# A change to a kernel

A Trainium2 kernel in raw Bass. Each change is traced through the code before it is run; then its result is given, and at the end why.

## The inputs

From the reference program:

~~~python
kernel_name = 'mk_decoder_preln_d2_seqx_r4_38a69a'
~~~

The reference program's inputs, by name, type and shape:

~~~text
x: float32 [8, 256, 256]
ctx_768: float32 [8, 256, 192]
L0_attn_Wq: float32 [4, 256, 256]
L0_attn_bq: float32 [4, 256]
L0_attn_Wk: float32 [4, 256, 256]
L0_attn_bk: float32 [4, 256]
L0_attn_Wv: float32 [4, 256, 256]
L0_attn_bv: float32 [4, 256]
L0_attn_Wo: float32 [4, 256, 256]
L0_attn_bo: float32 [4, 256]
L0_attn_W1: float32 [4, 256, 1024]
L0_attn_b1: float32 [4, 1024]
L0_attn_W2: float32 [4, 1024, 256]
L0_attn_b2: float32 [4, 256]
L0_attn_g1: float32 [4, 256]
L0_attn_be1: float32 [4, 256]
L0_attn_g2: float32 [4, 256]
L0_attn_be2: float32 [4, 256]
L0_attn_gf: float32 [256]
L0_attn_bef: float32 [256]
L0_xattn_Wv: float32 [128, 256]
L0_xattn_bv: float32 [128]
L0_xattn_Wt: float32 [128, 192]
L0_xattn_bt: float32 [128]
L0_ffn_gate_w: float32 [256, 8]
L0_ffn_w0: float32 [256, 256]
L0_ffn_b0: float32 [256]
L0_ffn_w1: float32 [256, 256]
L0_ffn_b1: float32 [256]
L1_attn_in_proj_w: float32 [1024, 256]
L1_attn_in_proj_b: float32 [1024]
L1_attn_conv_w: float32 [512, 1, 4]
L1_attn_conv_b: float32 [512]
L1_attn_x_proj_w: float32 [96, 512]
L1_attn_dt_proj_w: float32 [512, 64]
L1_attn_dt_proj_b: float32 [512]
L1_attn_out_proj_w: float32 [256, 512]
L1_attn_out_proj_b: float32 [256]
L1_attn_A_log: float32 [512, 16]
L1_attn_D: float32 [512]
L1_xattn_Wq: float32 [256, 512]
L1_xattn_Wk: float32 [192, 512]
L1_xattn_Wv: float32 [192, 512]
L1_xattn_Wo: float32 [512, 256]
L1_xattn_bo: float32 [256]
L1_ffn_Wr: float32 [256, 8]
L1_ffn_br: float32 [8]
L1_ffn_W1: float32 [8, 256, 1024]
L1_ffn_b1: float32 [8, 1024]
L1_ffn_W2: float32 [8, 1024, 256]
L1_ffn_b2: float32 [8, 256]
~~~

## The kernel

This version passes the check below. Parts that the changes do not touch are left out, as marked.

~~~python
import numpy as np
import concourse.bass as bass
from concourse import mybir
from contextlib import ExitStack
F32 = mybir.dt.float32
BF16 = mybir.dt.bfloat16
I32 = mybir.dt.int32
I16 = mybir.dt.int16
ALU = mybir.AluOpType
ACT = mybir.ActivationFunctionType
AX = mybir.AxisListType.X
P = 128
B, S, D = 8, 256, 256
N = B * S
NT = N // P
KC = D // P
PAIRS = B // 2
TT = 4
W = TT * P
L, H, HD, FF = 4, 16, 16, 1024
FM = FF // P
VA = 32
LN_EPS, ATT_EPS = 1e-5, 1e-6
HX, CT, E0 = 128, 192, 8
DI, NS, DTR, KCONV = 512, 16, 64, 4
BC = 2 * NS
IC = DI // P
NG = 2
UNITS = NS // NG * IC
QH, QD = 8, 64
QI = QH * QD
QC = QI // P
NE, EF, CAP = 8, 1024, N * 2 // 8
# ... lines 34 to 47 left out
LAST_SLOTS = (9, 12, 15, 18, 21, 24, 27, 30)
HEAD = "AAAAAAVVAAVVVVVAA"
HEAD_A, HEAD_V = HEAD.count("A"), HEAD.count("V")
LATE, LATE_X = 10, 2
C_ID, C_TRI, C_STRICT, C_ONES, C_BD = 0, 128, 256, 384, 512
# ... lines 53 to 73 left out
class Steps:
    def __init__(self, eng, sem):
        self.eng, self.sem, self.base, self.n = eng, sem, 0, 0
# ... lines 77 to 91 left out
    def passed(self, count):
        self.eng.wait_ge(self.sem, count)
# ... lines 94 to 118 left out
    body(PAIRS - 1, PAIRS - 2, None)
    body(None, PAIRS - 1, None)
def begun(p, q):
    if p is not None:
# ... lines 123 to 130 stand in the diff
    def __call__(self, *shape, rows=P):
        n = int(np.prod(shape))
        part = self.tile[0:rows, self.at:self.at + n]
# ... lines 134 to 139 left out
def decoder(nc, t, out):
    ctx = ExitStack()
    def sem(name):
        return ctx.enter_context(nc.semaphore(name))
    ts = bass.ts
# ... lines 145 to 147 left out
    xst = keep(NT, D)
    hst = keep(NT, D)
    const = keep(C_ALL)
    stats, mv, ve, rstd = keep(TT, 6), keep(TT, 2), keep(TT), keep(TT)
    lgall = keep(NT, 8)
    ident, tri = const[:, C_ID:C_ID + P], const[:, C_TRI:C_TRI + P]
    strict, ones = const[:, C_STRICT:C_STRICT + P], const[:, C_ONES:C_ONES + P]
# ... lines 155 to 180 left out
    w_in, w_xp, w_dt, w_out = a(KC, 2 * DI), a(IC, DTR + BC), a(DI), a(IC, D)
# ... lines 182 to 189 left out
    r_pair, r_r = rows2[:, 4 * D:6 * D], rows2[:, 6 * D:6 * D + NE]
# ... lines 191 to 193 left out
    last_kT, last_vv = a(QC, W), a(TT, QI)
# ... lines 195 to 203 left out
        first = 0 if p is None else PAIRS - 2
# ... lines 205 to 209 left out
    zs, xs, dt, dtx = a(IC, W), a(IC, W), a(IC, W), a(IC, W)
# ... lines 211 to 226 left out
    pexp, pT = [a(2, S) for _ in range(2)], [a(4, P) for _ in range(2)]
    at2, at2T = a(QI), a(QC, P)
# ... lines 229 to 237 left out
    above, level = a(NT, NE, NE), a(NT, NE, NE)
    cnt, sel, top = a(NT, NE), a(NT, NE), [a(NT, NE) for _ in range(2)]
    picked, before, rank = a(NT, NE), a(NT, NE), a(NT, NE)
    lt, rk, base, over = ([a(NT) for _ in range(2)] for _ in range(4))
    tags = [a(NT, 2) for _ in range(2)]
    gate = [one[:, :, 1] for one in tags]
    gexp = a(NT)
    into = [a(NT).bitcast(I32) for _ in range(2)]
    slot_tags, slot_rows = [a(TT, 2) for _ in range(2)], [a(TT).bitcast(I32) for _ in range(2)]
    weights_at = a.at
    w1e, w2e = [a(KC, EF) for _ in range(2)], [a(EF // P, D) for _ in range(2)]
    b1e, b2e = [a(EF // P) for _ in range(2)], [a(D) for _ in range(2)]
    xg, xgT, gTe, ye = [a(TT, D) for _ in range(2)], a(KC, W), a(EF // P, W), [a(TT, D) for _ in range(2)]
    assert a.at <= ARENA, a.at
    rows_to = nc.dram_tensor("rows_to_experts", (NE * CAP, D), F32, kind="Internal").ap()
    bc_rows = nc.dram_tensor("bc_rows", (BC, W), F32, kind="Internal").ap()
    tags_to = nc.dram_tensor("tags_to_experts", (NE * CAP, 2), F32, kind="Internal").ap()
    pa = [ctx.enter_context(nc.psum_tensor(f"pa{i}", [P, 512], F32)) for i in range(4)]
    pt = [ctx.enter_context(nc.psum_tensor(f"pt{i}", [P, 512], F32)) for i in range(2)]
    po = [ctx.enter_context(nc.psum_tensor(f"po{i}", [P, 512], F32)) for i in range(2)]
    bank_head, bank_score, bank_tr, bank_av = pt[0], pt[1], po[0], po[1]
    x_banks, z_banks = (pt[0], pa[0], pa[1], pa[2]), (pa[0], pa[2], pt[0], pt[1])
# ... lines 260 to 267 stand in the diff
    const_in, x_in = sem("const_in"), [sem(f"x_in{p}") for p in range(PAIRS)]
    qkv_w_in, wo_in, w1_in, w2_in = sem("qkv_w_in"), sem("wo_in"), sem("w1_in"), sem("w2_in")
    bvo_in, ln1_in, ln2_in = sem("bvo_in"), sem("ln1_in"), sem("ln2_in")
    dve_step, pool_step, act_step = sem("dve_step"), sem("pool_step"), sem("act_step")
# ... lines 272 to 289 left out
    late_done, late_out, tail_tr = sem("late_done"), sem("late_out"), sem("tail_tr")
    v2_done, v2_out = sem("v2_done"), sem("v2_out")
    proj_added = sem("proj_added")
    in_done, in_out, conv_ready, xs_ready, xp_done, xp_out = (
        sem(n) for n in ("in_done", "in_out", "conv_ready", "xs_ready", "xp_done", "xp_out"))
    dtp_done, soft_ready, dt_ready, bc_kept = (sem(n) for n in ("dtp_done", "soft_ready", "dt_ready", "bc_kept"))
    rows_in, starts_ready = [sem(f"rows_in{j}") for j in range(2)], sem("starts_ready")
    da_ready, scan_done, hc_ready, ysum_done, yg_ready, proj_done = (
        sem(n) for n in ("da_ready", "scan_done", "hc_ready", "ysum_done", "yg_ready", "proj_done"))
    s2_done, nm_ready, pexp_ready = (sem(n) for n in ("s2_done", "nm_ready", "pexp_ready"))
    pT_done, pT_out, av2_done, at2_ready, wo2_done = (sem(n) for n in ("pT_done", "pT_out", "av2_done", "at2_ready", "wo2_done"))
    route_done, wo2_out = sem("route_done"), sem("wo2_out")
# ... lines 302 to 305 left out
    logits_ready, sel_ready, rank_done, lt_ready, gexp_ready, places_ready = (
        sem(n) for n in ("logits_ready", "sel_ready", "rank_done", "lt_ready", "gexp_ready", "places_ready"))
# ... lines 308 to 325 left out
    def _(sp):
# ... lines 327 to 330 left out
        def layer_weights(l, first):
# ... lines 332 to 341 left out
            sp.dma_start(vecs[:, V_BV:V_G1, :], t["rows"][l, V_BV:V_G1].partition_broadcast(P)).then_inc(bvo_in, 16)
# ... lines 343 to 345 left out
            sp.dma_start(vecs[:, V_G1:V_B2, :], t["rows"][l, V_G1:V_B2].partition_broadcast(P)).then_inc(ln1_in, 16)
# ... lines 347 to 353 left out
            sp.dma_start(vecs[:, V_B2:, :], t["rows"][l, V_B2:].partition_broadcast(P)).then_inc(ln2_in, 16)
# ... lines 355 to 420 left out
        sp.wait_ge(scattered, 16 * 2 * NT)
        for j in range(2):
            expert_rows(j, j)
        sp.wait_ge(tags_sent, 16 * 2 * NT)
# ... lines 425 to 432 left out
    def _(pool):
# ... lines 434 to 503 left out
        def send_rows(first, end, places):
# ... lines 505 to 507 left out
            for i in range(first, end):
                if places == 1:
                    pool.wait_ge(av2_done, 16 * (PAIRS - 1) + i + 5)
                for k in range(2):
                    nc.gpsimd.indirect_dma_start(
                        out=rows_to, out_offset=bass.IndirectOffsetOnAxis(ap=into[k][:, i:i + 1], axis=0), in_=hst[:, i, :], in_offset=None,
                        bounds_check=NE * CAP - 1, oob_is_err=False).then_inc(scattered, 16)
# ... lines 515 to 542 left out
        for i in range(NT):
            for k in range(2):
                nc.gpsimd.indirect_dma_start(
                    out=tags_to, out_offset=bass.IndirectOffsetOnAxis(ap=into[k][:, i:i + 1], axis=0), in_=tags[k][:, i, :], in_offset=None,
                    bounds_check=NE * CAP - 1, oob_is_err=False).then_inc(tags_sent, 16)
# ... lines 548 to 558 left out
        for j in range(2):
            pool.wait_ge(ye_added[j], 16 * TT * (NE // 2))
    @block.scalar
    def _(act):
        def layer(n, attn, ffn, end, after):
            m = n - 1
            def input_evacuated(n, k):
                act.wait_ge(ht_done, 2 * n + k + 1)
                nc.scalar.copy(hT[:, k, :], po[k][:, :]).then_inc(ht_out, 1)
# ... lines 568 to 576 left out
            if ffn:
                for s in range(2):
                    act.wait_ge(ytr_done, 2 * m + s + 1)
                    nc.scalar.copy(yT[:, :, s * S:(s + 1) * S], pt[s][:, :].rearrange("p (k t) -> p k t", k=KC)).then_inc(ytr_out, 1)
# ... lines 581 to 584 left out
            for half in range(2):
                if ffn:
                    for i in range(FM // 2 * half, FM // 2 * (half + 1)):
                        act.wait_ge(up_done, FM * m + i + 1)
                        nc.scalar.activation(gT[:, i, :], pa[(i + 2) % 4][:, :], ACT.Gelu, bias=b1[:, i:i + 1]).then_inc(gelu_ready, 1)
                if attn and half == 0:
                    for c in range(KC):
                        act.wait_ge(den_done, 2 * n + c + 1)
                        nc.scalar.activation(rden[:, c, :], pt[c][:, :], ACT.Copy, bias=ATT_EPS).then_inc(den_out, 1)
            def scores_copied(s):
# ... lines 595 to 597 left out
                for g in range(4):
                    act.wait_ge(sc_done, 4 * (BLOCKS * n + block) + g + 1)
                    nc.scalar.copy(scm[:, (4 * block + g) % SLOTS, :, :], pa[g][:, :].rearrange("p (h q) -> p h q", h=4)).then_inc(sco_ready, 1)
# ... lines 601 to 610 left out
        def last_layer_and_first_head(head):
            m = LAST - 1
            def gelu(i):
                act.wait_ge(up_done, FM * m + i + 1)
                nc.scalar.activation(gT[:, i, :], pa[(i + 2) % 4][:, :], ACT.Gelu, bias=b1[:, i:i + 1]).then_inc(gelu_ready, 1)
            act.wait_ge(r1_ready, 2 * LAST)
            head(2)
            for s in range(2):
                act.wait_ge(ytr_done, 2 * m + s + 1)
                nc.scalar.copy(yT[:, :, s * S:(s + 1) * S], po[s][:, :].rearrange("p (k t) -> p k t", k=KC)).then_inc(ytr_out, 1)
# ... lines 621 to 641 left out
        def mixer(p, q, n, head_alone=False):
# ... lines 643 to 689 left out
            def x_half(c):
                act.wait_ge(in_done, 8 * n + c + 1)
                a_(xpad[:, c, :, 3:3 + S], x_banks[c][:, :].rearrange("p (s t) -> p s t", s=2), ACT.Identity,
                   bias=in_b[:, c:c + 1]).then_inc(in_out, 1)
            def z_half(c):
                act.wait_ge(in_done, 8 * n + IC + c + 1)
                a_(zs[:, c, :], z_banks[c][:, :], ACT.Silu, bias=in_b[:, IC + c:IC + c + 1]).then_inc(in_out, 1)
# ... lines 697 to 699 left out
            def late(k, dst, bank):
                act.wait_ge(late_done, LATE * tails + LATE_X * ends + k + 1)
# ... lines 702 to 704 left out
                nc.scalar.copy(dst, bank).then_inc(late_out, 1)
# ... lines 706 to 728 left out
            drain = 2 if at.lone else 0
            def value_out(m):
                act.wait_ge(v2_done, TT * q + m + 1)
                nc.scalar.copy(vv[:, m, :], value_banks[m][:, :]).then_inc(v2_out, 1)
            def last_out(k):
                if k < QC:
                    late(k, last_kT[:, k, :], bank_head)
                else:
                    act.wait_ge(v2_done, TT * p + k - QC + 1)
                    nc.scalar.copy(last_vv[:, k - QC, :], bank_head[:, :]).then_inc(v2_out, 1)
            def cross(i):
                if i % 2 == 0 and 1 <= i // 2 <= 16:
                    u = i // 2 - 1
                    tile, h0 = u // 4, 4 * (u % 4 // 2) + u % 2
# ... lines 743 to 751 left out
                if i % 2 == 1 and 0 <= (i - 3 - drain) // 2 < 16:
# ... lines 753 to 756 left out
                    nc.scalar.copy(pT[u % 2], at.tr[u % 2][:, :].rearrange("p (b i) -> p b i", b=4)).then_inc(pT_out, 1)
                if i % 8 == 3 + drain and i >= 11:
                    act.wait_ge(at2T_done, 4 * q + (i - 11 - drain) // 8 + 1)
                    nc.scalar.copy(at2T, at.rows[:, :].rearrange("p (k t) -> p k t", k=QC)).then_inc(at2T_out, 1)
            if p is not None:
                step.at(ACT_STEPS * p + 2)
                for i in range(UNITS):
# ... lines 764 to 771 left out
                    if n is None and i - 2 in LAST_SLOTS:
                        last_out(LAST_SLOTS.index(i - 2))
                    if n is not None:
                        head(i)
            elif n is None:
                for i in range(CROSS_SLOTS):
                    cross(i)
                    if i == 8:
                        top_gates(0, NT - TT, 1)
# ... lines 781 to 791 left out
            if n is not None:
                x_half(1)
                x_half(2)
                if p is not None:
# ... lines 796 to 801 stand in the diff
                conv_silu(1)
                conv_silu(2)
                if p is not None:
                    act.wait_ge(yg_ready, IC * p + IC)
# ... lines 806 to 808 left out
                nc.scalar.copy(dtr_bc, xp_bank[0:DTR + BC, :]).then_inc(xp_out, 1)
# ... lines 810 to 815 left out
                for half in halves:
                    a_(soft_e[:, half], soft_e[:, half], ACT.Exp, scale=-1.0).then_inc(soft_e_ready, 1)
# ... lines 818 to 821 left out
                for s in range(2):
                    late(s, xrT[:, :, s * S:(s + 1) * S], route_banks[s])
            if n is not None:
                for k, half in enumerate(halves):
# ... lines 826 to 833 stand in the diff
                    late(routed + 4 + s, xnT[:, :, s * S:(s + 1) * S], late_banks[s])
            if n is not None:
                step.at(ACT_STEPS * n)
                decay_value(0, decay_steps(0, decay_exp(0, n), n))
# ... lines 838 to 840 left out
            if n is None:
                for s in range(2):
                    late((LATE if p is not None else 0) + s, xrT[:, :, s * S:(s + 1) * S], route_banks[s])
        last_layer_and_first_head(mixer(None, None, 0, True))
        ssm_and_cross(act, mixer)
        top_gates(NT - TT, NT, 2)
        with act.Fori(0, NE // 2) as q:
            for j in range(2):
                for s in range(2):
                    act.wait_ge(tr3_done, 4 * q + 2 * j + s + 1)
                    nc.scalar.copy(xgT[:, :, s * S:(s + 1) * S], pt[s][:, :].rearrange("p (k t) -> p k t", k=KC)).then_inc(tr3_out, 1)
                act.wait_ge(we_in[j], 64 * q + 64)
                for m in range(EF // P):
                    act.wait_ge(up3_done, 16 * q + 8 * j + m + 1)
                    a_(gTe[:, m, :], pa[m % 4][:, :], ACT.Gelu, bias=b1e[j][:, m:m + 1]).then_inc(gelu3_ready, 1)
    @block.vector
    def _(dve):
# ... lines 858 to 894 left out
        def end_added(pair, group):
            dve.wait_ge(rstd_ready, group)
            rows, old = hst[:, ts(pair, TT), :], xst[:, ts(pair, TT), :]
# ... lines 898 to 903 left out
        def layer(n, attn, ffn, end, after, head=None):
# ... lines 905 to 920 left out
            def capped(j):
                dve.wait_ge(qk_done, 4 * n + j + 1)
                v.tensor_scalar(expq[:, j, :], pa[(j + 2) % 4][:, :], qkb[:, j:j + 1], 0.0, ALU.add, ALU.min).then_inc(min_ready, 1)
# ... lines 924 to 975 left out
            def mask_scores(tile):
# ... lines 977 to 979 left out
                for g in range(4):
                    dve.wait_ge(sc_done, 4 * (BLOCKS * n + block) + g + 1)
                    v.tensor_tensor(scm[:, (4 * block + g) % SLOTS, :, :], pa[g][:, :].rearrange("p (h q) -> p h q", h=4),
                                    tri.unsqueeze(1).broadcast_to([P, 4, P]), ALU.mult).then_inc(scm_ready, 1)
# ... lines 984 to 987 left out
            def ffn_residual(s):
                dve.wait_ge(down_done, 2 * m + s + 1)
                dve.wait_ge(yb_ready, 2 * m + s + 1)
                v.tensor_tensor(two(r1, s), po[s][:, :].rearrange("p (t d) -> p t d", t=2), two(yb, s), ALU.add).then_inc(down_out, 1)
# ... lines 992 to 1041 left out
        def compared(first, end):
            n = end - first
            lg = lgall[:, first:end, :]
            one, other = lg.unsqueeze(2).broadcast_to([P, n, NE, NE]), lg.unsqueeze(3).broadcast_to([P, n, NE, NE])
            mask = const[:, C_LOWER:C_LOWER + NE * NE].rearrange("p (e f) -> p e f", e=NE).unsqueeze(1).broadcast_to([P, n, NE, NE])
# ... lines 1047 to 1055 left out
        def chosen(first, end):
# ... lines 1057 to 1060 left out
            for k in range(2):
                step.after(v.tensor_tensor(picked[:, at], top[k][:, at], lgall[:, at], ALU.mult))
                step.after(v.tensor_reduce(lt[k][:, at], picked[:, at], AX, ALU.add))
            v.tensor_tensor(gexp[:, at], lt[1][:, at], lt[0][:, at], ALU.subtract).then_inc(lt_ready, 1)
            slots = slot0.unsqueeze(1).broadcast_to([P, end - first, NE])
            for k in range(2):
                step.after(v.tensor_tensor(picked[:, at], top[k][:, at], slots, ALU.mult))
# ... lines 1068 to 1074 stand in the diff
                step.after(v.tensor_tensor(before[:, i, :], total[:, i - 1, :], before[:, i - 1, :], ALU.add))
            at = slice(first, end)
            step.after(v.tensor_tensor(rank[:, at], pa[0][:, 0:NT * NE].rearrange("p (t e) -> p t e", t=NT)[:, at], before[:, at], ALU.add))
        def placed(first, end):
            at = slice(first, end)
            for k in range(2):
                step.after(v.tensor_tensor(picked[:, at], top[k][:, at], rank[:, at], ALU.mult))
                step.after(v.tensor_reduce(rk[k][:, at], picked[:, at], AX, ALU.add))
                step.after(v.tensor_scalar(over[k][:, at], rk[k][:, at], float(CAP), float(NE * CAP), ALU.is_ge, ALU.mult))
# ... lines 1084 to 1087 left out
        def weighed(first, end, ready):
            at = slice(first, end)
            dve.wait_ge(gexp_ready, ready)
            dve.wait_ge(tokens_in, 32)
# ... lines 1092 to 1099 stand in the diff
                counted(0, NT - TT)
            if i == 4:
                chosen(0, NT - TT)
            if i == 6:
                ranked(0, NT - TT, 1)
            if i == 8:
                placed(0, NT - TT)
            if i == 10:
                weighed(0, NT - TT, 1)
        def mixer(p, q, n, head_alone=False):
# ... lines 1110 to 1120 left out
            drain = 2 if at.lone else 0
            def wide(r, n):
                return r.unsqueeze(1).broadcast_to([P, n, r.shape[1]])
            def rows_of(pair):
                return [xst[:, bass.ds(pair * TT + i, 1), :].rearrange("p a d -> p (a d)") for i in range(TT)]
# ... lines 1126 to 1140 left out
            def inverse(count, norm):
                dve.wait_ge(head_a, HEAD_A * n + count)
# ... lines 1143 to 1152 left out
            def gate_logits():
                gates = part(10)[:, 0:TT * E0].rearrange("p (t e) -> p t e", t=TT)
                step.after(v.tensor_reduce(gmax, gates, AX, ALU.max))
                v.tensor_tensor(lg, gates, gmax.unsqueeze(2).broadcast_to([P, TT, E0]), ALU.subtract).then_inc(head_v, 1)
# ... lines 1157 to 1215 left out
            def cross(i):
                if i % 2 == 0 and i // 2 < 16:
                    u = i // 2
                    dve.wait_ge(s2_done, 16 * q + u + 1)
                    step.after(v.tensor_reduce(mx[:, u % 4, :], at.score[u % 2][:, :].rearrange("p (b j) -> p b j", b=2), AX, ALU.max))
                    v.tensor_scalar(nm[:, u % 4, :], mx[:, u % 4, :], -SCALE, None, ALU.mult).then_inc(nm_ready, 1)
                if i % 8 == 0 and i >= 8:
# ... lines 1223 to 1229 stand in the diff
                    row_of = xst[:, bass.ds(q * TT + tile, 1), :].rearrange("p a d -> p (a d)")
                    dve.wait_ge(wo2_done, 4 * q + tile + 1)
                    if tile == 0:
                        dve.wait_ge(xc_ready, q + 1)
                    v.tensor_tensor(row_of, at.out[:, 0:D], row_of, ALU.add).then_inc(wo2_out, 1)
            def drive(i):
# ... lines 1236 to 1240 left out
                v.tensor_tensor(uh[i % len(uh)], dtx[:, c, :].unsqueeze(1).broadcast_to([P, NG, W]), Bs[g % 2], ALU.mult).then_inc(u_ready, 1)
# ... lines 1242 to 1256 left out
            def convolved(c):
                dve.wait_ge(in_out, 8 * n + c + 1)
# ... lines 1259 to 1269 left out
            def step_sizes():
                halves = [slice(0, IC // 2), slice(IC // 2, IC)]
                for k, half in enumerate(halves):
                    dve.wait_ge(soft_e_ready, 2 * n + k + 1)
                    v.tensor_scalar(soft_d[:, half], soft_e[:, half], 1.0, None, ALU.add).then_inc(soft_u_ready, 1)
# ... lines 1275 to 1280 left out
                for k, half in enumerate(halves):
                    dve.wait_ge(soft_ready, 2 * n + k + 1)
                    step.after(v.scalar_tensor_tensor(soft_l[:, half], soft_d[:, half], 1.0, soft_l[:, half], ALU.is_gt, ALU.mult))
                    v.tensor_tensor(dt[:, half], dt[:, half], soft_l[:, half], ALU.add).then_inc(dt_ready, 1)
                    dve.wait_ge(dt_ready, 2 * n + k + 1)
                    v.tensor_tensor(dtx[:, half], dt[:, half], xs[:, half], ALU.mult).then_inc(dtx_ready, 1)
# ... lines 1287 to 1298 left out
            if p is not None:
                for c in range(IC):
                    dve.wait_ge(ysum_done, UNITS * p + UNITS - IC + c + 1)
                    step.after(v.scalar_tensor_tensor(dtx[:, c, :], xs[:, c, :], skip[:, c:c + 1], pa[c][:, :], ALU.mult, ALU.add))
                    v.tensor_tensor(dtx[:, c, :], dtx[:, c, :], zs[:, c, :], ALU.mult).then_inc(yg_ready, 1)
# ... lines 1304 to 1310 left out
                    end_statistics(PAIRS - 1)
                    end_added(PAIRS - 1, GROUPS + 3)
            if p is not None:
                rows, pair = rows_of(p), xst[:, ts(p, TT), :]
                for s in range(2):
                    half = xst[:, bass.ds(p * TT + 2 * s, 2), :]
                    dve.wait_ge(proj_done, 2 * p + s + 1)
                    v.tensor_tensor(half, proj_banks[s][:, :].rearrange("p (t d) -> p t d", t=2), half, ALU.add).then_inc(proj_added, 1)
                dve.wait_ge(proj_added, 2 * p + 2)
                v.tensor_tensor(pair, pair, wide(r_out, TT), ALU.add).then_inc(xc_ready, 1)
                hold(dve, xc_ready, p + 1)
                statistics(rows)
            if q is not None:
                cross(UNITS + 3 + drain)
                dve.wait_ge(wo2_out, 4 * q + 4)
                step.apart(v.tensor_tensor(xst[:, ts(q, TT), :], xst[:, ts(q, TT), :], wide(r_xo, TT), ALU.add))
            if p is not None:
                if q is not None:
                    dve.wait_ge(tail_tr, p)
                scaled(tail_group + 1, rows, xnt).then_inc(xn_ready, 1)
# ... lines 1331 to 1333 left out
                for c in range(IC):
                    dve.wait_ge(abs_ready, IC * n + c + 1)
                    v.tensor_scalar(dt[:, c, :], dt_banks[c][:, :], dt_b[:, c:c + 1], 0.0, ALU.add, ALU.max).then_inc(relu_ready, 1)
            if q is not None:
# ... lines 1338 to 1347 stand in the diff
            assert step.n == want, (step.n, want)
        layer(LAST, None, (L - 1, PAIRS - 1), PAIRS - 2, None, mixer(None, None, 0, True))
        step.at(L * PAIRS * (ATTN_STEPS + FFN_STEPS) + (PAIRS - 1) * END_STEPS)
        dve.wait_ge(h_ready, LAYERS_DONE)
# ... lines 1352 to 1354 left out
        dve.wait_ge(logits_ready, PAIRS)
        compared(NT - TT, NT)
        counted(NT - TT, NT)
        chosen(NT - TT, NT)
        ranked(NT - TT, NT, 2)
        placed(NT - TT, NT)
        weighed(NT - TT, NT, 2)
        def experts_out(q, first):
            for j in range(2):
# ... lines 1364 to 1366 left out
                def evicted(s):
                    dve.wait_ge(down3_done[j], 2 * q + s + 1)
                    v.tensor_tensor(two(ye[j], s), po[s][:, :].rearrange("p (t d) -> p t d", t=2),
                                    b2e[j].unsqueeze(1).broadcast_to([P, 2, D]), ALU.add).then_inc(down3_out[j], 1)
# ... lines 1371 to 1392 left out
    def _(pe):
        mm = nc.tensor.matmul
# ... lines 1395 to 1397 left out
        def layer(n, attn, ffn, end, after):
# ... lines 1399 to 1416 left out
            def weigh(block):
                s, part = block // 3, block % 3
                keys_of, half_of = 2 * s + part // 2, (part + 1) // 2
                for c in range(KC):
                    for odd in range(2):
                        for j in range(4):
# ... lines 1423 to 1428 left out
                            last = mm(pt[s][ts(j, VA), c * S + half_of * P:c * S + (half_of + 1) * P], vpad[:, keys_of, at:at + VA],
                                      scm[:, (4 * block + j) % SLOTS, 2 * c + odd, :], start=part == 0 and c == 0 and odd == 0, stop=True,
                                      skip_group_check=True, tile_position=(0, VA * j))
                last.then_inc(av_done, 1)
            def denominators():
                pe.wait_ge(reach_ready, n + 1)
                for c in range(KC):
                    mm(pt[c][:, :], head_block, reach[:, c, :], start=True, stop=True).then_inc(den_done, 1)
# ... lines 1437 to 1599 left out
            head(23)
            head(24)
        flat_sel = sel.rearrange("p t e -> p (t e)")
        def ranks(first, end, ready):
# ... lines 1604 to 1610 stand in the diff
            turns = (bank_head,) if p is not None else pt
            tT, vT, tsq, vsq, tn, eb = similarity_tiles(p)
            at = cross_banks(p, n)
            ahead = 1 if at.lone else 0
            def part(u):
                free = HEAD[:max(u - len(turns) + 1, 0)]
                if "A" in free:
                    pe.wait_ge(head_a, HEAD_A * n + free.count("A"))
                if "V" in free:
                    pe.wait_ge(head_v, HEAD_V * n + free.count("V"))
                return turns[u % len(turns)][:, :]
            def text():
                bank = part(0)
                pe.wait_ge(ctxn_in, 32 * n + 32)
                mm(bank, w_st[:, 0, :], ctxN, start=True, stop=False)
                mm(bank, w_st[DTR:P, 1, :], ctxN_more, start=False, stop=True).then_inc(head_done, 1)
            def text_norm():
                bank = part(1)
                pe.wait_ge(head_a, HEAD_A * n + 1)
                mm(bank, ones, tsq, start=True, stop=True).then_inc(head_done, 1)
# ... lines 1631 to 1698 left out
            def state_sum(i):
                g, c = i // IC, i % IC
                pe.wait_ge(hc_ready, UNITS * p + i + 1)
                for n in range(NG):
                    last = mm(pa[c][:, :], ident, uh[i % len(uh)][:, n, :], start=g == 0 and n == 0, stop=g == NS // NG - 1 and n == NG - 1)
                last.then_inc(ysum_done, 1)
            def scores2(u, banks=at.score, keys=last_kT if at.lone else kT):
                tile, j, e = u // 4, u % 4 // 2, u % 2
                if u > ahead:
                    pe.wait_ge(pexp_ready, 16 * q + u - ahead)
                if not at.lone and u >= 6 and u % 4 == 2:
                    pe.wait_ge(wo2_out, 4 * q + u // 4)
                for b in range(2):
                    last = mm(banks[u % 2][:, b * S:(b + 1) * S], qT[ts(e, QD), 2 * j + b, ts(tile, P)],
                              keys[ts(e, QD), 2 * j + b, (tile // 2) * S:(tile // 2 + 1) * S], start=True, stop=True)
                last.then_inc(s2_done, 1)
            def weights_transposed(u):
                pe.wait_ge(pexp_ready, 16 * q + u + 1)
                if u > ahead:
                    pe.wait_ge(pT_out, 16 * q + u - ahead)
                if not at.lone and u >= 5 and u % 4 == 1:
                    pe.wait_ge(at2T_out, 4 * q + u // 4)
                if at.lone and u == 0:
                    pe.wait_ge(v2_out, TT * q + TT)
                if not at.lone and u in (2, 3):
                    pe.wait_ge(v2_out, TT * q + u + 1)
                for b in range(2):
                    for k in range(2):
                        last = transposed(at.tr[u % 2][:, ts(2 * b + k, P)], pexp[u % 2][:, b, ts(k, P)])
                last.then_inc(pT_done, 1)
            def weigh2(u):
                tile, h0 = u // 4, 4 * (u % 4 // 2) + u % 2
# ... lines 1731 to 1741 stand in the diff
            def late_bank(k):
                if k >= 4:
                    pe.wait_ge(late_out, late_base + routed + k - 3)
                return late_banks[k % 4][:, :]
            def keys(m, bank=None):
                if bank is None:
                    bank = late_bank(m)
                mm(bank, w_k[:, 0, ts(m, P)], ctxT[:, 0, :], start=True, stop=False)
                mm(bank, w_k[0:CT - P, 1, ts(m, P)], ctxT[0:CT - P, 1, :], start=False, stop=True).then_inc(late_done, 1)
            def values(m, bank=None):
                if bank is None:
                    bank = value_banks[m][:, :]
                    if m == 1:
                        pe.wait_ge(v2_out, TT * q + 1)
                mm(bank, ctxT[:, 0, ts(m, P)], w_v[:, 0, :], start=True, stop=False)
                mm(bank, ctxT[0:CT - P, 1, ts(m, P)], w_v[0:CT - P, 1, :], start=False, stop=True).then_inc(v2_done, 1)
# ... lines 1758 to 1764 left out
            def queries(m):
                bank = late_bank(6 + m)
                pe.wait_ge(late_out, late_base + routed + 6)
                for c in range(KC):
                    last = mm(bank, w_q[:, c, ts(m, P)], xnT[:, c, :], start=c == 0, stop=c == KC - 1)
                last.then_inc(late_done, 1)
            def last_step(k):
# ... lines 1772 to 1775 left out
                elif k <= QC:
                    pe.wait_ge(late_out, late_base + k)
                else:
                    pe.wait_ge(v2_out, TT * p + k - QC)
                if k < QC:
                    keys(k, bank)
                else:
                    values(k - QC, bank)
# ... lines 1784 to 1789 stand in the diff
                if i < 2 and not at.lone:
                    values(i)
                if i % 2 == 1 and i // 2 < 16:
# ... lines 1793 to 1795 left out
                if i in (4, 6) and not at.lone:
                    values(i // 2)
                if i % 8 == 2 and i >= 10:
                    tile = i // 8 - 1
                    pe.wait_ge(at2_ready, 4 * q + tile + 1)
                    if at.lone:
# ... lines 1802 to 1804 left out
                    for c in range(QC):
                        last = transposed(at.rows[:, ts(c, P)], at2[:, ts(c, P)])
                    last.then_inc(at2T_done, 1)
                if i % 8 == 3 + 2 * ahead and i >= 11 + 2 * ahead:
                    tile = i // 8 - 1
                    pe.wait_ge(at2T_out, 4 * q + tile + 1)
                    if not at.lone:
                        pe.wait_ge(pexp_ready, 16 * q + min(4 * tile + 6, 16))
                    for c in range(QC):
                        last = mm(at.out[:, 0:D], at2T[:, c, :], w_o[:, c, :], start=c == 0, stop=c == QC - 1)
# ... lines 1815 to 1818 left out
            for i in range(UNITS + 1):
# ... lines 1820 to 1827 left out
                elif p is not None and i in LAST_SLOTS:
                    last_step(LAST_SLOTS.index(i))
            if n is not None:
                for c in range(1, IC):
# ... lines 1832 to 1846 stand in the diff
                            last = mm(proj_banks[s][:, ts(i, D)], dtx[:, c, ts(2 * s + i, P)], w_out[:, c, :], start=c == 0, stop=c == IC - 1)
                    last.then_inc(proj_done, 1)
# ... lines 1849 to 1854 stand in the diff
                pe.wait_ge(in_out, 8 * n + 3)
                for c in range(IC):
                    pe.wait_ge(xs_ready, IC * n + c + 1)
                    last = mm(xp_bank[0:DTR + BC, :], w_xp[:, c, :], xs[:, c, :], start=c == 0, stop=c == IC - 1)
                last.then_inc(xp_done, 1)
                pe.wait_ge(in_out, 8 * n + 4)
                in_half(IC + 1, z_banks[1])
                pe.wait_ge(xp_out, n + 1)
                for c in range(IC):
                    if c == 0 and p is not None:
                        pe.wait_ge(proj_added, 2 * p + 1)
                    if c == 1:
                        pe.wait_ge(in_out, 8 * n + 5)
                    if c == 3:
                        pe.wait_ge(in_out, 8 * n + 6)
                    mm(dt_banks[c][:, :], w_dt[:, ts(c, P)], dtr, start=True, stop=True).then_inc(dtp_done, 1)
            if p is not None:
                pe.wait_ge(proj_added, 2 * p + 2)
# ... lines 1873 to 1887 left out
            def router(copied):
                pe.wait_ge(late_out, copied)
                for i in range(TT):
                    for c in range(KC):
                        last = mm(route_bank[:, ts(i, NE)], xrT[:, c, ts(i, P)], w_r[:, c, :], start=c == 0, stop=c == KC - 1)
                last.then_inc(route_done, 1)
            if n is not None and q is not None:
                rows_routed()
            if p is not None:
                if n is not None:
                    pe.wait_ge(w_cross_in, CROSS_W_IN)
                    pe.wait_ge(ctx_in, 32 * p + 32)
                    for m in range(4):
                        if m >= 2:
                            pe.wait_ge(in_out, 8 * n + 5 + m)
                        keys(m)
                for s in range(2):
                    tail_transposed(s)
                pe.sem_inc(tail_tr, 1)
            if n is not None and q is not None:
# ... lines 1908 to 1922 stand in the diff
            if p is not None:
                pe.wait_ge(late_out, late_base + LATE + (LATE_X if q is not None else 0))
        last_layer_and_first_head(mixer(None, None, 0, True))
        ssm_and_cross(pe, mixer)
        ranks(NT - TT, NT, 2)
        def experts(q, first):
            for j in range(2):
                pe.wait_ge(xg_in[j], 16 * q + 16)
                for s in range(2):
                    if j:
                        pe.wait_ge(tr3_out, 4 * q + s + 1)
                    for c in range(KC):
                        for i in range(2):
                            last = transposed(pt[s][:, ts(2 * c + i, P)], xg[j][:, 2 * s + i, ts(c, P)])
# ... lines 1937 to 1939 left out
                for m in range(EF // P):
                    if m >= 4:
                        pe.wait_ge(gelu3_ready, 16 * q + 8 * j + m - 3)
                    for c in range(KC):
                        last = mm(pa[m % 4][:, :], w1e[j][:, c, ts(m, P)], xgT[:, c, :], start=c == 0, stop=c == KC - 1)
# ... lines 1945 to 1958 left out
def host_arrays(inputs):
    f = {k: np.asarray(a) for k, a in inputs.items()}
    c = np.ascontiguousarray
    rows = [f["L0_attn_" + n] for n in ("bv", "bo", "g1", "be1", "b2", "g2", "be2")]
# ... lines 1963 to 2005 left out
~~~

## The check

Each version is built for the chip and then run in the instruction-level simulator with its race detector on. The run must end, and the outputs must be finite and agree with the reference within bounds. A version can fail by a data race, a semaphore race, a deadlock, NaN or inf, wrong values, a read of memory that it has not written, or a refusal by the build. The simulator fills memory that was never written with NaN and refuses most reads of bytes that still belong to an earlier tile. The race detector takes semaphore waits and drains, with what follows from them, as order. Queue order serves between TensorE's matmuls and transposes, except in the row-tile case below; on another engine it does not order a compute instruction's write after an earlier compute instruction's read, whatever the distance. It also counts as data races, when nothing orders them, two engines on one PSUM bank and 32-partition quadrant, reads included; two matmuls from different row tiles of one tiling mode into one bank and quadrant; and two Pool instructions in which different Q7 cores both read or both write the same 16 partitions, the cores being counted from each operand's start partition. A wait on an engine's compute instruction covers its earlier compute instructions. Most reads of SBUF or PSUM bytes last written under another tensor's name are refused, padding included.

## Change 1, to the kernel above

~~~diff
--- before.py
+++ after.py
@@ -123,8 +123,8 @@
         return p + 1, p, 0 if q is None else q
     return (0, 0, 0) if q is None else (PAIRS, PAIRS, q)
 class CrossBanks:
-    def __init__(self, lone, score, tr, out):
-        self.lone, self.score, self.tr, self.rows, self.out = lone, score, tr, out[0], out[1]
+    def __init__(self, lone, score, tr, out, av):
+        self.lone, self.score, self.tr, self.rows, self.out, self.av = lone, score, tr, out[0], out[1], av
 class Arena:
     def __init__(self, tile, at):
         self.tile, self.at, self.top = tile, at, at
@@ -260,8 +260,8 @@
     proj_banks, xp_bank = (pa[3], pt[0]), pa[1]
     def cross_banks(p, n):
         if p is None and n is None:
-            return CrossBanks(True, lone_score, lone_tr, (lone_out, lone_out))
-        return CrossBanks(False, (bank_score, bank_score), (bank_tr, bank_tr), (bank_tr, bank_score))
+            return CrossBanks(True, lone_score, lone_tr, (lone_out, lone_out), (bank_av, pa[1]))
+        return CrossBanks(False, (bank_score, bank_score), (bank_tr, bank_tr), (bank_tr, bank_score), (bank_av, bank_av))
     value_banks, route_banks, route_bank = (po[1], po[1], po[0], po[0]), (pa[2], pa[3]), pa[2]
     lone_score, lone_tr, lone_out = (pt[1], pt[0]), (po[0], pa[3]), pa[2]
     dt_banks, late_banks = (pa[3], pa[0], pa[1], pa[2]), (po[0], po[1], pt[0], pt[1])
@@ -796,6 +796,8 @@
                     act.wait_ge(ysum_done, UNITS * p + UNITS)
                 x_half(3)
                 conv_silu(0)
+            if p is not None and n is None:
+                last_out(len(LAST_SLOTS) - 1)
             if crossing:
                 cross(UNITS + 3)
             if n is not None:
@@ -826,8 +828,6 @@
                     act.wait_ge(soft_u_ready, 2 * n + k + 1)
                     a_(soft_l[:, half], soft_d[:, half], ACT.Ln).then_inc(soft_ready, 1)
             if p is not None:
-                if n is None:
-                    last_out(len(LAST_SLOTS) - 1)
                 for k in range(4) if n is not None else ():
                     late(routed + k, kT[:, k, :], late_banks[k])
                 for s in range(2):
@@ -1068,7 +1068,7 @@
                 step.after(v.tensor_reduce(base[k][:, at], picked[:, at], AX, ALU.add))
         def ranked(first, end, ready):
             dve.wait_ge(rank_done, ready)
-            total = pa[1][:, 0:NT * NE].rearrange("p (t e) -> p t e", t=NT)
+            total = pa[0][:, NT * NE:2 * NT * NE].rearrange("p (t e) -> p t e", t=NT)
             if first == 0:
                 step.after(v.memset(before[:, 0, :], 0.0))
             for i in range(max(first, 1), end):
@@ -1092,8 +1092,13 @@
             step.after(v.tensor_scalar(gate[0][:, at], gexp[:, at], 1.0, None, ALU.add))
             step.after(v.reciprocal(gate[0][:, at], gate[0][:, at]))
             v.tensor_tensor(gate[1][:, at], gate[0][:, at], gexp[:, at], ALU.mult).then_inc(tags_ready, 1)
+        def logits_kept(pair):
+            dve.wait_ge(route_done, pair + 1)
+            v.tensor_tensor(lgall[:, ts(pair, TT), :], route_bank[:, 0:TT * NE].rearrange("p (t e) -> p t e", t=TT),
+                            r_r.unsqueeze(1).broadcast_to([P, TT, NE]), ALU.add).then_inc(logits_ready, 1)
         def early_routing(i):
             if i == 0:
+                logits_kept(PAIRS - 2)
                 dve.wait_ge(logits_ready, PAIRS - 1)
                 compared(0, NT - TT)
             if i == 2:
@@ -1223,7 +1228,7 @@
                     tile = i // 8 - 1
                     dve.wait_ge(av2_done, 16 * q + 4 * tile + 4)
                     step.after(v.reciprocal(sm[:, tile, :], sm[:, tile, :]))
-                    v.tensor_tensor(at2.rearrange("p (h d) -> p h d", h=QH), bank_av[:, :].rearrange("p (h d) -> p h d", h=QH),
+                    v.tensor_tensor(at2.rearrange("p (h d) -> p h d", h=QH), at.av[tile % 2][:, :].rearrange("p (h d) -> p h d", h=QH),
                                     sm[:, tile, :].unsqueeze(2).broadcast_to([P, QH, QD]), ALU.mult).then_inc(at2_ready, 1)
                 if i % 8 == 3 + drain and i >= 11 + drain:
                     tile = (i - 11 - drain) // 8
@@ -1338,10 +1343,8 @@
                 scaled(cross_group + 1, rows_of(q), [xr[:, i, :] for i in range(TT)]).then_inc(xr_ready, 1)
             if n is not None:
                 step_sizes()
-            if q is not None:
-                dve.wait_ge(route_done, q + 1)
-                v.tensor_tensor(lgall[:, ts(q, TT), :], route_bank[:, 0:TT * NE].rearrange("p (t e) -> p t e", t=TT), wide(r_r, TT), ALU.add)\
-                    .then_inc(logits_ready, 1)
+            if q is not None and (n is not None or p is None):
+                logits_kept(q)
             want = (HEAD_STEPS - (HEAD_ALONE if first else 0) if n is not None else 0) + (TAIL_STEPS if p is not None else 0) + (CROSS_STEPS if q is not None else 0)
             want += END_STEPS if first else 0
             want += ROUTED_EARLY if p is None and n is None else 0
@@ -1604,7 +1607,10 @@
             pe.wait_ge(sel_ready, ready)
             at = slice(first * NE, end * NE)
             mm(pa[0][:, at], strict, flat_sel[:, at], start=True, stop=True)
-            mm(pa[1][:, at], ones, flat_sel[:, at], start=True, stop=True).then_inc(rank_done, 1)
+            mm(pa[0][:, NT * NE + first * NE:NT * NE + end * NE], ones, flat_sel[:, at], start=True, stop=True).then_inc(rank_done, 1)
+        def kept_busy(bank, count):
+            for _ in range(count):
+                mm(bank[:, :], ident, last_kT[:, 0, :], start=True, stop=True)
         def mixer(p, q, n, head_alone=False):
             heads, tails, ends = begun(p, q)
             late_base = LATE * tails + LATE_X * ends
@@ -1731,11 +1737,11 @@
                 pe.wait_ge(pT_out, 16 * q + u + 1)
                 if u == 0:
                     pe.wait_ge(v2_out, TT * q + 2)
-                if u % 4 == 0 and tile:
-                    pe.wait_ge(at2_ready, 4 * q + tile)
+                if u % 4 == 0 and tile > ahead:
+                    pe.wait_ge(at2_ready, 4 * q + tile - ahead)
                 for b in range(2):
                     for k in range(2):
-                        last = mm(bank_av[:, ts(h0 + 2 * b, QD)], pT[u % 2][:, 2 * b + k, :],
+                        last = mm(at.av[tile % 2][:, ts(h0 + 2 * b, QD)], pT[u % 2][:, 2 * b + k, :],
                                   (last_vv if at.lone else vv)[:, 2 * (tile // 2) + k, ts(h0 + 2 * b, QD)], start=k == 0, stop=k == 1)
                 last.then_inc(av2_done, 1)
             routed = LATE_X if q is not None and n is not None else 0
@@ -1784,6 +1790,8 @@
             def cross_scores(i):
                 if at.lone and i == 6:
                     ranks(0, NT - TT, 1)
+                if at.lone and i == 10:
+                    pe.wait_ge(logits_ready, q)
                 if i % 2 == 0 and i // 2 + ahead < 16:
                     scores2(i // 2 + ahead)
             def cross(i):
@@ -1832,15 +1840,25 @@
                     if p is not None:
                         pe.wait_ge(yg_ready, IC * p + c)
                     in_half(c, x_banks[c])
+            if p is not None and n is None:
+                for c in range(IC):
+                    pe.wait_ge(yg_ready, IC * p + c + 1)
+                    if c == 0:
+                        pe.wait_ge(v2_out, TT * p + TT)
+                    for s in range(2):
+                        for i in range(2):
+                            last = mm(proj_banks[s][:, ts(i, D)], dtx[:, c, ts(2 * s + i, P)], w_out[:, c, :], start=c == 0 and i == 0, stop=c == IC - 1,
+                                      skip_group_check=True)
+                        if c == IC - 1:
+                            last.then_inc(proj_done, 1)
+            if at.lone:
+                kept_busy(pa[0], 1)
             if q is not None:
                 cross(UNITS + 1)
                 cross(UNITS + 2)
-            if p is not None:
+            if p is not None and n is not None:
                 pe.wait_ge(yg_ready, IC * p + IC)
-                if n is not None:
-                    pe.wait_ge(in_out, 8 * n + 1)
-                else:
-                    pe.wait_ge(v2_out, TT * p + TT)
+                pe.wait_ge(in_out, 8 * n + 1)
                 for s in range(2):
                     for i in range(2):
                         for c in range(IC):
@@ -1849,6 +1867,12 @@
             if q is not None:
                 for i in range(UNITS + 3, UNITS + 4 + 2 * ahead):
                     cross(i)
+            if at.lone:
+                pe.wait_ge(at2_ready, 4 * q + TT)
+                kept_busy(po[1], 6)
+            if p is not None and n is None:
+                pe.wait_ge(late_out, late_base + QC)
+                kept_busy(pa[1], 7)
             if n is not None:
                 pe.wait_ge(in_out, 8 * n + 2)
                 in_half(IC, z_banks[0])
@@ -1908,15 +1932,15 @@
                 router(late_base + routed)
             if p is not None:
                 for m in range(4):
+                    if n is None and m == 3:
+                        pe.wait_ge(late_out, late_base + LATE - 2)
+                        scores2(0, lone_score, last_kT)
                     queries(m)
-                if n is None:
-                    pe.wait_ge(late_out, late_base + LATE - 2)
-                    scores2(0, lone_score, last_kT)
             if n is None:
                 rows_routed()
                 router(late_base + (LATE if p is not None else 0) + LATE_X)
             if p is not None:
-                if q is not None:
+                if q is not None and n is not None:
                     pe.wait_ge(logits_ready, q + 1)
             if n is not None:
                 pe.wait_ge(in_out, 8 * n + 8)
~~~

### Trace

1. The hunks in order.
 - `CrossBanks` gains `av`: lone `(bank_av, pa[1])` = (po[1], pa[1]), otherwise (po[1], po[1]).
 - ACT: `last_out(7)` moves from after the exp/ln part to before `cross(UNITS + 3)`, for p set and n None.
 - DVE `ranked`: `total` moves from pa[1] to pa[0] columns NT*NE on.
 - DVE: new `logits_kept(pair)`, called in `early_routing(0)` for pair PAIRS-2; the tail call becomes conditional.
 - DVE `cross`: at2 reads `at.av[tile % 2]`.
 - PE `ranks`: the ones product goes to pa[0]; new `kept_busy`.
 - PE `weigh2`: bank `at.av[tile % 2]`, wait moved back by `ahead`.
 - PE `cross_scores`: at i == 10, lone, wait `logits_ready >= q`.
 - PE: projection for the last tail moved ahead of `cross(UNITS+1)`, with c outermost; `kept_busy` on pa[0], po[1], pa[1].
 - PE: `scores2(0, ...)` moved before `queries(3)`; the `logits_ready` wait is dropped for n None.

2. Phases. PAIRS = 4. Lone is p None, n None, q = 3. The step before it is p = 3, q = 2, n None; call it T. In T, DVE skips `logits_kept(2)`, since `n is not None or p is None` is false. The lone phase does it at `early_routing(0)` as `logits_kept(PAIRS - 2)`: route_done >= 3, reading route_bank = pa[2]. logits_ready then reaches 3 and `dve.wait_ge(logits_ready, PAIRS - 1)` = 3 passes. The lone tail's `logits_kept(3)` gives 4 = PAIRS. The counts agree, with no self-deadlock.

3. Is pa[2] overwritten before that read? In lone, pa[2] is `lone_out`, used for `at.rows` and `at.out`. The first PE write is at `i % 8 == 2 and i >= 10`, hence i = 10. `cross_scores(10)` waits `logits_ready >= q` = 3. Whether `cross_scores(i)` precedes the transposes at i = 10, which are in `cross`, depends on the caller, which is partly left out. The name order suggests scores come first. Nothing before i = 10 writes pa[2]: lone scores use pt[1]/pt[0], tr po[0]/pa[3], av po[1]/pa[1], ranks pa[0]. ACT's reads of pa[2] through route_banks are ahead of the router by late_out. Closed.

4. Ranks in pa[0]. NT = 16, NE = 8, so NT*NE = 128. The first product writes columns 0..96 and 128..224; the second call writes 96..128 and 224..256. All fit in 512 columns. The `start=True` of a later product clears the bank's bits but not its data, as the Trainium skill's PSUM page states, and every product is a single matmul. `total[:, i-1]` reads 128 + 8(i-1) on, matching the write. The increment follows both products in PE order. For the second call, i = 12 reads total 11, kept from the first call, provided no pa[0] write comes between.

5. Does `kept_busy(pa[0], 1)` come between? It runs in lone, after the `UNITS + 1` loop, before `cross(UNITS+1)`. UNITS = 8*4 = 32. It writes all of pa[0], columns 0..512, with last_kT. ranks(0,12,1) ran at i = 6. Two questions follow: do later reads need the first ranks, and is DVE still reading pa[0]?
 - Second call: `for i in range(max(first, 1), end)` with first 12 begins at i = 12 and reads `total[:, 11, :]`, columns 128+88..128+96 of pa[0]. Those columns were written only by the first call.
 - The second call's ones product writes 128+96..128+128. So total 11 would be last_kT values, were pa[0] overwritten.

6. The loop header's printed lines are `for i in range(max(first, 1), end):` followed by `before[:, i] = total[:, i-1] + before[:, i-1]`. For i = 12, `before[12] = total[11] + before[11]`. The printed lines of `kept_busy` are `mm(bank[:, :], ident, last_kT[:, 0, :], start=True, stop=True)`, the full bank. last_kT is `a(QC, W)`, so `last_kT[:, 0, :]` is 512 wide, and ident gives the copy.

7. Is the caller really lone at that line? `if at.lone: kept_busy(pa[0], 1)`, and `at = cross_banks(p, n)` is lone for p None and n None, the same phase as `ranks(0, NT - TT, 1)`, whose guard is `at.lone and i == 6`. The scores run inside the loop over UNITS + 1 or in left-out lines 1820–1827, which precede the new lines. For lone, p is None and n is None, so the left-out branch may be a `CROSS_SLOTS` loop, as ACT has `for i in range(CROSS_SLOTS)`. In either case i = 6 precedes: `cross(UNITS+1)` continues the index after this point. The second `ranks(NT - TT, NT, 2)` comes after `ssm_and_cross`. So the order on PE is ranks 1, kept_busy(pa[0]), ranks 2.

8. Does `ranked` have its total 11 kept elsewhere? In `ranked(0, 12, 1)` the loop is `range(1, 12)`, reaching before[11] from total[10]. total[11] is not read. The line that might copy or recompute it would sit among lines 1074, which is printed in full as a diff context line; `for i in range(max(first, 1), end):` is followed at once by the `step.after` line. So total[11] is read first in the second call. Before the change pa[1] held it with no write to pa[1] in lone, as av was po[1] only.

9. Effect of step 5. before[12] receives last_kT[:, 0, 88+128 = 216..224) plus before[11], instead of token counts. Ranks for token tiles 12..15 then become non-integer key-projection sums. Slot numbers `into` for the last 512 tokens are wrong: rows collide, fall at other slots or are dropped. Is a race reported earlier? `rank` in `ranked(0,...)` reads pa[0] on DVE at early_routing(6), long before; PE's order after that read comes through `pexp_ready`/`at2_ready` waits. DVE places at2 at i = 16, 24, 32, and PE's earlier at2_ready waits (tile 1 at i = 18, incremented after DVE's i = 16) follow early_routing(6). "A wait on an engine's compute instruction covers its earlier compute instructions", so the pa[0] read is ordered. The later read by `ranked(12,16,2)` follows rank_done 2. No race.

10. The remaining places.
 - kept_busy(po[1], 6) waits at2_ready 4q+4, covering DVE's read of both av banks.
 - weigh2 in pa[1] at tile 1: pa[1] was last written by kept_busy(pa[1], 7) in T. The earlier reads of pa[1] in T are DVE's ysum reads, covered by yg_ready.
 - The T projection: proj_banks = (pa[3], pt[0]). pt[0] = bank_head is emptied by last_out(7), waited by v2_out 4p+4. pa[3] needs yg_ready for c = 3, but the c = 0 trip writes pa[3] after yg_ready of c = 0 only. DVE reads pa[c] for c = 3 later.

11. That last point must be examined. `ysum` for c = 3 accumulates in pa[3]; DVE reads `pa[c][:, :]` under ysum_done, c from 0 to 3, incrementing yg_ready each. On the c = 0 trip, PE waits yg_ready 4p+1 and v2_out 4p+4, then writes proj_banks[0] = pa[3] with `start=True`. DVE may still be to read pa[3] for c = 3. But proj_banks at that line prints `(pa[3], pt[0])`. v2_out comes from ACT, and last_out(7) waits v2_done from PE at LAST_SLOTS 30; it implies nothing about DVE's yg for c = 3. ACT's other work there need not wait on yg. So the read of ysum 3 on DVE and the PE write of pa[3] are unordered: a PSUM race, with overwritten sums. The old code waited `yg_ready, IC * p + IC` first.

12. Could another PE wait cover it? After the UNITS loop PE runs, for p set and n None, only the new block before the projection. yg_ready 4p+1 says DVE finished c = 0. Nothing printed orders c = 3's read before that write.

13. Ranking. The pa[3] write is met in T, before the lone phase, and a race detector needs no unlucky schedule to report it. The pa[0] overwrite gives wrong values only at the end. The forecast is a data race on pa[3] between the first projection matmul and DVE's last `scalar_tensor_tensor`, with wrong routing behind it.

Verdict before the run: it fails with a data race (chance of passing: 3 in 100).

### Result

The version failed with a data race.

~~~text
PsumBankConflict: PSUM bank conflict (core 0): DVE READ(pa3) and the earlier PE WRITE(pa3) both use PSUM bank 3, partitions 0-31, and nothing orders them: the earlier instruction is PE instruction #5842 and engine DVE is only synchronized with PE instructions through #5832.
Prior Instruction I-12534 :  PE Matmult out=[dt.float32@pa3_set+256:[[512, 128], [1, 256]]] in=[dt.float32@arena_set+50370:[[52800, 128], [1, 256]], dt.float32@arena_set+24183:[[52800, 128], [1, 128]]] start_tensor_calc=False stop_tensor_calc=False tile_size=(128, 128) tile_position=(0, 0) 
Current Instruction I-7590 : DVE TensorScalarPtr wait:S[ysum_done]>=128 out=[dt.float32@arena_set+25079:[[52800, 128], [1, 512]]] in=[dt.float32@arena_set+20983:[[52800, 128], [1, 512]], dt.float32@arena_set+51191:[[52800, 128], [1, 1]], dt.float32@pa3_set:[[512, 128], [1, 512]]] op0=AluOpType.mult reverse0=False op1=AluOpType.add reverse1=False apply_transpose=False is_tensor_scalar_addr=False is_scalar_tensor_tensor=True is_tensor_tensor_scan=False negate_second_output=False  update:S[dve_step]++1
~~~

## Trying a fix

Step 11 found it: PE #5842 projects into `pa3` before DVE I-7590 (`ysum_done`>=128) reads it. A repair needs a bank already read at c = 0: `pa[0]`, which keeps the early projection. The slip of steps 5 to 8, `kept_busy(pa[0], 1)` over the totals, moves to `pt[1]`.

~~~diff
--- before.py
+++ after.py
@@ -259,4 +259,5 @@
     x_banks, z_banks = (pt[0], pa[0], pa[1], pa[2]), (pa[0], pa[2], pt[0], pt[1])
     proj_banks, xp_bank = (pa[3], pt[0]), pa[1]
+    last_proj_banks = (pa[0], pt[0])
     def cross_banks(p, n):
         if p is None and n is None:
@@ -1321,5 +1322,5 @@
                     half = xst[:, bass.ds(p * TT + 2 * s, 2), :]
                     dve.wait_ge(proj_done, 2 * p + s + 1)
-                    v.tensor_tensor(half, proj_banks[s][:, :].rearrange("p (t d) -> p t d", t=2), half, ALU.add).then_inc(proj_added, 1)
+                    v.tensor_tensor(half, (last_proj_banks if n is None else proj_banks)[s][:, :].rearrange("p (t d) -> p t d", t=2), half, ALU.add).then_inc(proj_added, 1)
                 dve.wait_ge(proj_added, 2 * p + 2)
                 v.tensor_tensor(pair, pair, wide(r_out, TT), ALU.add).then_inc(xc_ready, 1)
@@ -1848,10 +1849,10 @@
                     for s in range(2):
                         for i in range(2):
-                            last = mm(proj_banks[s][:, ts(i, D)], dtx[:, c, ts(2 * s + i, P)], w_out[:, c, :], start=c == 0 and i == 0, stop=c == IC - 1,
+                            last = mm(last_proj_banks[s][:, ts(i, D)], dtx[:, c, ts(2 * s + i, P)], w_out[:, c, :], start=c == 0 and i == 0, stop=c == IC - 1,
                                       skip_group_check=True)
                         if c == IC - 1:
                             last.then_inc(proj_done, 1)
             if at.lone:
-                kept_busy(pa[0], 1)
+                kept_busy(pt[1], 1)
             if q is not None:
                 cross(UNITS + 1)
~~~

The wait for `yg_ready` at c = 0 now covers the last read of `pa[0]`, and `proj_added` covers its evacuation before the ranks reuse it. Score 14 in `pt[1]` is past once `pexp_ready` admits its transposes. The totals survive for the second ranking. The risk is a left-out use of either bank, or a hidden order fault in the moved logits, scores or attention banks; passing is still more likely. Chance of passing: 77 in 100.

The patched version passed the check.

The run confirms that no reported race or wrong value is left in the simulator; it was not run on a chip. The patch cures the fault with no added wait and gives up no part of the early projection. The hunk that moves `kept_busy` to `pt[1]` was not tested alone, so its need is not proven by a run. That `pt[1]` is free there rests on left-out lines: the callers of `cross_scores` and `weights_transposed`, and the reads of the scores on ACT. The try says that a repair needs a bank already read at c = 0, which is too strong: the old wait for `yg_ready` at `IC * p + IC` before the first product would also order the write into `pa[3]`, but it would give up the early projection.

## Why change 1 failed

Two engines must not be on one PSUM bank and quadrant unordered, reads included. The rule comes from the check and from the Trainium skill's PSUM page, which says that such a meeting raises `PSUM_COLLISION`. Before the change `pe.wait_ge(yg_ready, IC * p + IC)` stood ahead of the projection, so every state sum had been read. A chip would be exposed too: besides the collision, the product can overwrite an unread sum.

The trace in hindsight. Steps 11 and 12 decided it. Step 10 already names the place, "the c = 0 trip writes pa[3] after yg_ready of c = 0 only", and step 11 works it out.

Step 9 leaves i = 8 (tile 0) out of DVE's at2 places, which changes nothing. Its bracket "88+128 = 216..224)" is misformed, but the columns named are right.

The second fault of steps 5 to 8, `kept_busy(pa[0], 1)` overwriting `total[:, 11, :]`, was not reached by the first run. The patched version no longer has it, since it writes `pt[1]` there. Its effect on values was never run.

Step 13 names the first projection matmul, where the message names one of the trip c = 1: its `dtx` operand at 24183 is `dtx[:, 1, 128:256]`, as `dtx[:, 3, :]` lies at 25079. The fault is the same.

Step 3 rested, like step 7, on a left-out caller.

To carry over. When an accumulation over several banks is moved ahead by waiting per chunk, check that each destination bank's earlier readers on other engines are covered by a wait that stands before the first write into that bank; a wait that stands only before a later chunk is too late.
